# A change to a kernel

A Trainium2 kernel in raw Bass. Each change is traced through the code before it is run; then its result is given, and at the end why.

## The inputs

From the reference program:

~~~python
kernel_name = 'mk_sandwich_d1_jaxref_r4_7fc7d1'
_drawn_inputs = setup_inputs
def setup_inputs(seed: int=0):
    np.random.seed(seed)
    _w = jnp.asarray
    def _L0_attn_setup():
        import jax, jax.numpy as jnp
        import numpy as np
        B, S, D = (2, 512, 256)
        H = 16
        HD = D // H
        SCALE = HD ** (-0.5)
        key = jax.random.key(seed)
        ks = jax.random.split(key, 9)
        init = lambda k, shape: jax.random.normal(k, shape, dtype=jnp.float32) * (1.0 / np.sqrt(shape[-1]))
        return {'x': jax.random.normal(ks[0], (B, S, D), dtype=jnp.float32), 'wq': init(ks[1], (D, D)), 'bq': jnp.zeros((D,), jnp.float32), 'wk': init(ks[2], (D, D)), 'bk': jnp.zeros((D,), jnp.float32), 'wv': init(ks[3], (D, D)), 'bv': jnp.zeros((D,), jnp.float32), 'wo': init(ks[4], (D, D)), 'bo': jnp.zeros((D,), jnp.float32)}
    _L0_attn_in = _L0_attn_setup()
    def _L0_ffn_setup():
        import jax, jax.numpy as jnp
        import numpy as np
        TOP_K = 2
        key = jax.random.key(seed)
        ks = jax.random.split(key, 6)
        B, S, D, E = (8, 1024, 256, 8)
        s = 1.0 / np.sqrt(D)
        return {'x': jax.random.normal(ks[0], (B, S, D), dtype=jnp.float32), 'Wr': jax.random.normal(ks[1], (D, E), dtype=jnp.float32) * s, 'br': jnp.zeros((E,), dtype=jnp.float32), 'W1': jax.random.normal(ks[2], (E, D, D), dtype=jnp.float32) * s, 'b1': jnp.zeros((E, D), dtype=jnp.float32), 'W2': jax.random.normal(ks[3], (E, D, D), dtype=jnp.float32) * s, 'b2': jnp.zeros((E, D), dtype=jnp.float32)}
    _L0_ffn_in = _L0_ffn_setup()
    _d = {'L0_attn_x': _L0_attn_in['x'], 'L0_attn_wq': _L0_attn_in['wq'], 'L0_attn_bq': _L0_attn_in['bq'], 'L0_attn_wk': _L0_attn_in['wk'], 'L0_attn_bk': _L0_attn_in['bk'], 'L0_attn_wv': _L0_attn_in['wv'], 'L0_attn_bv': _L0_attn_in['bv'], 'L0_attn_wo': _L0_attn_in['wo'], 'L0_attn_bo': _L0_attn_in['bo'], 'L0_ffn_Wr': _L0_ffn_in['Wr'], 'L0_ffn_br': _L0_ffn_in['br'], 'L0_ffn_W1': _L0_ffn_in['W1'], 'L0_ffn_b1': _L0_ffn_in['b1'], 'L0_ffn_W2': _L0_ffn_in['W2'], 'L0_ffn_b2': _L0_ffn_in['b2']}
    _x0 = _d['L0_attn_x']
    _d['L0_attn_x'] = jax.random.normal(jax.random.fold_in(jax.random.key(seed), 1), (4, 2048, 256), dtype=_x0.dtype)
    del _x0
    return _d
def setup_inputs(seed=0):
    import zlib
    import numpy as np
    out = dict(_drawn_inputs(seed))
    spreads = {'L0_attn_bq': (0.0, 0.1),
     'L0_attn_bk': (0.0, 0.1),
     'L0_attn_bv': (0.0, 0.1),
     'L0_attn_bo': (0.0, 0.1),
     'L0_ffn_br': (0.0, 0.1),
     'L0_ffn_b1': (0.0, 0.1),
     'L0_ffn_b2': (0.0, 0.1)}
    factors = {}
    for name, (base, spread) in spreads.items():
        noise = np.random.default_rng([zlib.crc32(name.encode()), seed]).standard_normal(out[name].shape)
        drawn = base * np.exp(spread * noise) if base else spread * noise
        out[name] = jnp.asarray(drawn.astype(out[name].dtype))
    for name, factor in factors.items():
        out[name] = (out[name] * factor).astype(out[name].dtype)
    return out
~~~

## The kernel

This version passes the check below. Parts that the changes do not touch are left out, as marked.

~~~python
from contextlib import ExitStack
import concourse.bass as bass
from concourse import mybir
F32 = mybir.dt.float32
BF16 = mybir.dt.bfloat16
I32 = mybir.dt.int32
ALU = mybir.AluOpType
ACT = mybir.ActivationFunctionType
AX = mybir.AxisListType
P = 128
B, S, D = 4, 2048, 256
H, HD = 16, 16
E = 8
KD = D // P
CH = 512
TT = CH // P
NC = S // CH
NT = S // P
HG = 4
NG = H // HG
VW = 32
EPS = 1e-5
SCALE = float(HD) ** -0.5
NEG = -1e30
SLOTS = [(0, 0), (0, 1), (1, 0), (0, 2), (1, 1), (2, 0)]
KR = HD * len(SLOTS)
class Chain:
    def __init__(self, eng, sem, base):
        self.eng, self.sem, self.base, self.n = eng, sem, base, 0
# ... lines 30 to 34 left out
LN_MARKS = 4
class LayerNorm:
    def __init__(self, nc, sb, name):
        self.nc = nc
        self.stats = sb(name + "_stats", [P, TT, 6], F32)
        self.tmp = sb(name + "_tmp", [P, 4, TT], F32)
        self.mean = sb(name + "_mean", [P, TT], F32)
        self.var = sb(name + "_var", [P, TT], F32)
        self.std = sb(name + "_std", [P, TT], F32)
        self.rstd = sb(name + "_rstd", [P, TT], F32)
    def variance(self, chain, src, var_done):
        v, st, tmp = self.nc.vector, self.stats, self.tmp
        for t in range(TT):
            last = v.bn_stats(st[:, t, :], src[:, t])
        chain.mark(last)
        chain.wait()
        v.tensor_tensor(tmp[:, 0, :], st[:, :, 1], st[:, :, 4], ALU.subtract)
        v.tensor_tensor(tmp[:, 1, :], st[:, :, 2], st[:, :, 5], ALU.add)
        chain.mark(v.tensor_tensor(tmp[:, 2, :], st[:, :, 1], st[:, :, 4], ALU.add))
        chain.wait()
        v.scalar_tensor_tensor(out=tmp[:, 3, :], in0=tmp[:, 0, :], scalar=float(D // 4), in1=tmp[:, 0, :],
                               op0=ALU.mult, op1=ALU.mult)
        chain.mark(v.tensor_scalar(self.mean[:, :], tmp[:, 2, :], 0.5, None, ALU.mult))
        chain.wait()
        v.tensor_tensor(self.var[:, :], tmp[:, 3, :], tmp[:, 1, :], ALU.add).then_inc(var_done, 1)
    def root(self, eps, std_done):
        self.nc.scalar.activation(self.std[:, :], self.var[:, :], ACT.Sqrt, bias=eps[:, 0:1],
                                  scale=1.0 / D).then_inc(std_done, 1)
    def normalise(self, chain, src, dst):
        v = self.nc.vector
        chain.mark(v.reciprocal(self.rstd[:, :], self.std[:, :]))
        chain.wait()
        for t in range(TT):
            last = v.tensor_scalar(dst[:, t], src[:, t], self.mean[:, t:t + 1], self.rstd[:, t:t + 1],
                                   ALU.subtract, ALU.mult)
        return last
class Constants:
    IDENT, EPS_SET, BUILT = 2, 3, 6 + E
    LOADS = 4
    def __init__(self, nc, ctx):
        def sb(name, shape, dt):
            return ctx.enter_context(nc.sbuf_tensor(name, shape, dt))
        self.nc = nc
        self.ident = sb("ident", [P, P], F32)
        self.identb = sb("identb", [P, P], BF16)
        self.above = sb("above", [P, P], BF16)
        self.eps = sb("eps", [P, 1], F32)
        self.place = sb("place", [1, E], F32)
        self.wo = sb("wo", [P, KD, D], F32)
        self.bo = sb("bo", [P, D], F32)
        self.wr = sb("wr", [P, KD, E], F32)
        self.br = sb("br", [1, E], F32)
        self.set = ctx.enter_context(nc.semaphore("const_set"))
        self.loaded = ctx.enter_context(nc.semaphore("const_loaded"))
    def build_first(self, pool):
        self.nc.gpsimd.memset(self.ident[:, :], 0.0).then_inc(self.set, 1)
        pool.wait_ge(self.set, 1)
        self.nc.gpsimd.affine_select(out=self.ident[:, :], in_=self.ident[:, :], compare_op=ALU.not_equal,
                                     fill=1.0, base=0, pattern=[[-1, P]], channel_multiplier=1
                                     ).then_inc(self.set, 1)
        self.nc.gpsimd.memset(self.eps[:, :], EPS).then_inc(self.set, 1)
    def build_rest(self, pool):
        self.nc.gpsimd.memset(self.above[:, :], 0.0).then_inc(self.set, 1)
        pool.wait_ge(self.set, 4)
        self.nc.gpsimd.tensor_copy(self.identb[:, :], self.ident[:, :]).then_inc(self.set, 1)
        self.nc.gpsimd.affine_select(out=self.above[:, :], in_=self.above[:, :], compare_op=ALU.is_ge, fill=NEG,
                                     base=0, pattern=[[-1, P]], channel_multiplier=1).then_inc(self.set, 1)
        for e in range(E):
            pool.wait_ge(self.set, 6 + e)
            self.nc.gpsimd.memset(self.place[:, e:e + 1], float(e - E)).then_inc(self.set, 1)
    def load(self, sp, ins):
        sp.dma_start(self.wo[:, :], ins["wo"].rearrange("(k p) n -> p k n", p=P)).then_inc(self.loaded, 16)
        sp.dma_start(self.wr[:, :], ins["wr"].rearrange("(k p) n -> p k n", p=P)).then_inc(self.loaded, 16)
        sp.dma_start(self.bo[:, :], ins["bo"].partition_broadcast(P)).then_inc(self.loaded, 16)
        sp.dma_start(self.br[:, :], ins["br"].unsqueeze(0)).then_inc(self.loaded, 16)
class Groups:
    LOADS = 2 * len(SLOTS) + 2
    def __init__(self, nc, ctx, qk_scr, v_scr):
        self.nc, self.qk_scr, self.v_scr = nc, qk_scr, v_scr
        self.qT = ctx.enter_context(nc.sbuf_tensor("g_qT", [P, 2, HG, S], BF16))
        self.kT = ctx.enter_context(nc.sbuf_tensor("g_kT", [P, 2, HG, S], BF16))
        self.vS = ctx.enter_context(nc.sbuf_tensor("g_v", [P, 2, NT, HG * VW], F32))
        self.loaded = [ctx.enter_context(nc.semaphore(f"g_loaded{p}")) for p in range(2)]
    def write_ones(self, done):
        self.nc.gpsimd.memset(self.kT[KR:KR + 1, :, :, :], 1.0).then_inc(done, 1)
    def load(self, sp, at, g):
        for t, buf in enumerate((self.qT, self.kT)):
            for s, slot in enumerate(SLOTS):
                sp.dma_start(buf[s * HD:(s + 1) * HD, g],
                             self.qk_scr[t, slot[t], bass.ds(at * HG * HD, HG * HD), :]
                             .rearrange("(h d) n -> d h n", d=HD)).then_inc(self.loaded[g], 16)
        for t in range(0, NT, NT // 2):
            sp.dma_start(self.vS[:, g, t:t + NT // 2], self.v_scr[bass.ds(at, 1), t * P:(t + NT // 2) * P]
                         .rearrange("a (t p) n -> p (a t) n", p=P)).then_inc(self.loaded[g], 16)
def stage_a(nc, ins, qk_scr, v_scr, consts, groups, shared):
    with ExitStack() as ctx:
        def sb(name, shape, dt):
            return ctx.enter_context(nc.sbuf_tensor(name, shape, dt))
        def pb(name, shape, dt):
            return ctx.enter_context(nc.psum_tensor(name, shape, dt))
        def sem(name):
            return ctx.enter_context(nc.semaphore(name))
# ... lines 137 to 140 left out
        bvb = sb("a_bv", [P, D], F32)
        room = 2 * TT * D
        x_sb, xn = (shared[:, i * room:(i + 1) * room].rearrange("p (b t d) -> p b t d", b=2, t=TT) for i in range(2))
        xT = shared[:, 2 * room:3 * room].rearrange("p (b k n) -> p b k n", b=2, k=KD)
        full, rest = (shared[:, i * room:(i + 1) * room].rearrange("p (i n) -> p i n", i=2 * KD) for i in (3, 4))
        parts = sb("a_parts", [P, 2, 2 * KD, 3, CH], BF16)
        v_sb = sb("a_v", [P, 2, TT, H * VW], F32)
        ln = LayerNorm(nc, sb, "a_ln")
        psT = pb("a_psT", [P, KD, CH], F32)
        psQK = pb("a_psQK", [P, 2 * KD, CH], F32)
        psV = pb("a_psV", [P, TT, D], F32)
        w_ld = sem("a_w_ld")
        x_ld = [sem(f"a_x_ld{p}") for p in range(2)]
# ... lines 154 to 166 left out
        v_done = sem("a_v_done")
        chunk_done = sem("a_chunk_done")
        stored = [sem(f"a_stored{p}") for p in range(2)]
        STORES = 2 * KD + NG
        x_t = ins["x"].rearrange("b (c t p) d -> (b c) p t d", p=P, t=TT)
        block = ctx.enter_context(nc.Block())
        def batches(eng, body):
            with eng.Fori(0, B - 1) as b:
                body(b, False)
            body(B - 1, True)
        @block.sync
        def _(sp):
            sp.dma_start(x_sb[:, 0], x_t[0]).then_inc(x_ld[0], 16)
            for i, name in enumerate(("wq", "wk", "wv")):
                sp.dma_start(w[:, i], ins[name].rearrange("(k p) n -> p k n", p=P)).then_inc(w_ld, 16)
            with nc.allow_non_contiguous_dma(reason="512 words of bias"):
                for i, name in enumerate(("bq", "bk")):
                    sp.dma_start(bqk[:, i], ins[name].rearrange("(k p) -> p k", p=P)).then_inc(w_ld, 16)
            sp.dma_start(bvb[:, :], ins["bv"].partition_broadcast(P)).then_inc(w_ld, 16)
            sp.dma_start(x_sb[:, 1], x_t[1]).then_inc(x_ld[1], 16)
            def body(b, last):
                for c in range(NC):
                    n = b * NC + c
                    p = c % 2
                    if not (last and c >= NC - 3):
                        sp.wait_ge(xn_done, n + 2)
                        load_x(n + 3, 1 - p)
                    sp.wait_ge(chunk_done, n + 1 + 1)
                    for t in range(2):
                        for m in range(KD):
                            sp.dma_start(qk_scr[t, :, bass.ds(b * D + m * P, P), c * CH:(c + 1) * CH]
                                         .rearrange("s p n -> p s n"),
                                         parts[:, p, t * KD + m]).then_inc(stored[p], 16)
                    for g in range(NG):
                        sp.dma_start(v_scr[bass.ds(b * NG + g, 1), c * CH:(c + 1) * CH, :]
                                     .rearrange("a (t p) n -> p (a t) n", p=P),
                                     v_sb[:, p, :, g * HG * VW:(g + 1) * HG * VW]).then_inc(stored[p], 16)
                    if last and c == 0:
                        for q in range(2):
                            sp.wait_ge(stored[q], 16 + 16 * STORES * NC // 2)
                        groups.load(sp, 0, 0)
            def load_x(n, p):
                sp.dma_start(x_sb[:, p], x_t[bass.ds(n, 1)].rearrange("a p t d -> p (a t) d")).then_inc(x_ld[p], 16)
            sp.wait_ge(xn_done, 1)
            load_x(2, 0)
            batches(sp, body)
            for p in range(2):
                sp.wait_ge(stored[p], 16 + 16 * STORES * B * NC // 2)
            consts.load(sp, ins)
        @block.gpsimd
        def _(pool):
            consts.build_first(pool)
            nc.gpsimd.memset(v_sb[:, :, :, :], 0.0).then_inc(v_set, 1)
            pool.wait_ge(v_set, 1)
            nc.gpsimd.memset(v_sb[:, :, :, :].rearrange("p b t (h e) -> p (b t h) e", e=VW)[:, :, HD:HD + 1],
                             1.0).then_inc(v_set, 1)
            pool.wait_ge(v_set, 2)
            groups.write_ones(v_set)
            pool.wait_ge(v_set, 3)
            consts.build_rest(pool)
        @block.vector
        def _(v):
            def variance(b, c):
                chain = Chain(v, chain_s, (b * NC + c) * LN_MARKS)
                v.wait_ge(x_ld[c % 2], (b * 2 + c // 2 + 1) * 16)
                ln.variance(chain, x_sb[:, c % 2], var_done)
                return chain
            def normalise(chain, b, c):
                v.wait_ge(std_done, b * NC + c + 1)
                ln.normalise(chain, x_sb[:, c % 2], xn[:, c % 2]).then_inc(xn_done, 1)
            def body(b, last):
                for c in range(NC):
                    n = b * NC + c
                    p = c % 2
                    after = (b, c + 2) if c + 2 < NC else None if last else (b + 1, c + 2 - NC)
                    if after:
                        chain = variance(*after)
                    v.wait_ge(chunk_done, n + 1)
                    v.wait_ge(hi_done, n + 1)
                    nc.vector.tensor_tensor(rest[:, :, :], full[:, :, :], parts[:, p, :, 0],
                                            ALU.subtract).then_inc(rest_done, 1)
                    if after:
                        normalise(chain, *after)
                    v.wait_ge(mid_done, n + 1)
                    nc.vector.tensor_tensor(parts[:, p, :, 2], rest[:, :, :], parts[:, p, :, 1], ALU.subtract)
                    v.wait_ge(v_done, n + 1)
                    for t in range(0, TT, 2):
                        ins_ = nc.vector.tensor_tensor(
                            v_sb[:, p, t:t + 2].rearrange("p t (h e) -> p t h e", e=VW)[:, :, :, 0:HD],
                            psV[:, t:t + 2].rearrange("p t (h e) -> p t h e", e=HD),
                            bvb[:, :].rearrange("p (h e) -> p h e", e=HD).unsqueeze(1).to_broadcast([P, 2, H, HD]),
                            ALU.add)
                    ins_.then_inc(chunk_done, 1)
            normalise(variance(0, 0), 0, 0)
            normalise(variance(0, 1), 0, 1)
            v.wait_ge(v_set, 2)
            v.wait_ge(w_ld, 6 * 16)
            nc.vector.tensor_scalar(bqs[:, :], bqk[:, 0], SCALE, None, ALU.mult).then_inc(b_scaled, 1)
            batches(v, body)
        @block.scalar
        def _(act):
            def root(b, c):
                act.wait_ge(var_done, b * NC + c + 1)
                ln.root(consts.eps, std_done)
            def copy_xT(b, c):
                act.wait_ge(turned, b * NC + c + 1)
                nc.scalar.copy(xT[:, c % 2], psT[:, :, :]).then_inc(xT_done, 1)
            def body(b, last):
                for c in range(NC):
                    n = b * NC + c
                    p = c % 2
                    after = None if last and c == NC - 1 else (b, c + 1) if c + 1 < NC else (b + 1, 0)
                    for i in range(2 * KD):
                        act.wait_ge(qk_done, n * 2 * KD + i + 1)
                        t, m = divmod(i, KD)
                        nc.scalar.activation(full[:, i], psQK[:, i], ACT.Identity,
                                             bias=bqs[:, m:m + 1] if t == 0 else bqk[:, 1, m:m + 1],
                                             scale=SCALE if t == 0 else 1.0).then_inc(full_s, 1)
                    if after:
                        copy_xT(*after)
                    act.wait_ge(stored[p], 16 + (b * 2 + c // 2) * 16 * STORES)
                    act.wait_ge(full_s, (n + 1) * 2 * KD)
                    nc.scalar.copy(parts[:, p, :, 0], full[:, :, :]).then_inc(hi_done, 1)
                    if c + 2 < NC:
                        root(b, c + 2)
                    elif not last:
                        root(b + 1, c + 2 - NC)
                    act.wait_ge(rest_done, n + 1)
                    nc.scalar.copy(parts[:, p, :, 1], rest[:, :, :]).then_inc(mid_done, 1)
            act.wait_ge(consts.set, consts.EPS_SET)
            for p in range(2):
                act.sem_inc(stored[p], 16)
            root(0, 0)
            root(0, 1)
            copy_xT(0, 0)
            act.wait_ge(b_scaled, 1)
            batches(act, body)
        @block.tensor
        def _(pe):
            def turn(b, c):
                pe.wait_ge(xn_done, b * NC + c + 1)
                for k in range(KD):
                    for t in range(TT):
                        ins_ = nc.tensor.transpose(psT[:, k, t * P:(t + 1) * P], xn[:, c % 2, t, k * P:(k + 1) * P],
                                                   ident[:, :])
                ins_.then_inc(turned, 1)
            def body(b, last):
                for c in range(NC):
                    n = b * NC + c
                    p = c % 2
                    pe.wait_ge(xT_done, n + 1)
                    for i in range(2 * KD):
                        t, m = divmod(i, KD)
                        for k in range(KD):
                            ins_ = nc.tensor.matmul(psQK[:, i], w[:, t, k, m * P:(m + 1) * P], xT[:, p, k],
                                                    start=(k == 0), stop=(k == KD - 1))
                        ins_.then_inc(qk_done, 1)
                    if c + 1 < NC:
                        turn(b, c + 1)
                    elif not last:
                        turn(b + 1, 0)
                    pe.wait_ge(chunk_done, n + 1)
                    for t in range(TT):
                        for k in range(KD):
                            ins_ = nc.tensor.matmul(psV[:, t], xT[:, p, k, t * P:(t + 1) * P], w[:, 2, k],
                                                    start=(k == 0), stop=(k == KD - 1))
                    ins_.then_inc(v_done, 1)
            pe.wait_ge(consts.set, consts.IDENT)
            pe.wait_ge(w_ld, 6 * 16)
            pe.sem_inc(chunk_done, 1)
            turn(0, 0)
            batches(pe, body)
GK = sum(TT * (c + 1) for c in range(NC))
BK = 2 * GK
KEY_STEPS = [(g, c, kt) for g in range(2) for c in range(NC) for kt in range(TT * (c + 1))]
PV_LAG = 2
BANKS = 3
PBUF = 4
NPAIR = B * NG // 2
CHUNKS = 2 * NC
SLOTS_OF_STEP = 3
# ... lines 348 to 368 left out
MAX_JOBS = max_jobs()
# ... lines 370 to 389 left out
def pair_jobs(done, until, even=None):
# ... lines 391 to 415 left out
QUICK = 1.2
MARGIN = 3
# ... lines 418 to 420 left out
LEAD = next(n for n in range(len(MAX_JOBS)) if in_time(pair_jobs(n, n + len(MAX_JOBS))))
N_LEAD = sum(x[1] == 0 for x in MAX_JOBS[:LEAD])
BODY_JOBS = pair_jobs(LEAD, LEAD + len(MAX_JOBS))
FIRST = next(n for n in range(LEAD + 1) if in_time(pair_jobs(n, LEAD + len(MAX_JOBS), BODY_JOBS)))
FIRST_JOBS = pair_jobs(FIRST, LEAD + len(MAX_JOBS), BODY_JOBS)
LEAD_JOBS = [x for x in MAX_JOBS[:FIRST] if x[1] == 0]
LAST_JOBS = pair_jobs(LEAD, len(MAX_JOBS))
N_BODY = sum(len(slot) for slots in BODY_JOBS for slot in slots)
assert N_BODY % BANKS == 0 and BK % PBUF == 0
def stage_b(nc, consts, groups, ctx_all):
    with ExitStack() as ctx:
        def sb(name, shape, dt):
            return ctx.enter_context(nc.sbuf_tensor(name, shape, dt))
        def pb(name, shape, dt):
            return ctx.enter_context(nc.psum_tensor(name, shape, dt))
        def sem(name):
            return ctx.enter_context(nc.semaphore(name))
# ... lines 438 to 459 left out
        LOADS = Groups.LOADS
        block = ctx.enter_context(nc.Block())
        def pairs(eng, body):
            body(0, FIRST_JOBS, False)
            with eng.Fori(1, NPAIR - 1) as it:
                body(it, BODY_JOBS, False)
            body(NPAIR - 1, LAST_JOBS, True)
# ... lines 467 to 469 left out
        def _(sp):
            def place_max(q, g, c, r):
                sp.wait_ge(ring_free, r + 1)
                for h in range(HG):
                    sp.dma_start(qT[KR:KR + 1, g % 2, h, c * CH:(c + 1) * CH].rearrange("o (q n) -> o q n", n=P),
                                 nmT[h * TT:(h + 1) * TT, c % 2, :]).then_inc(nm_ld[g % 2][c], 16)
            def body(it, steps, last):
                i = len(LEAD_JOBS) if steps is FIRST_JOBS else N_LEAD
                for j, slots in enumerate(steps):
                    for job in sum(slots, []):
                        if job[0] == "turn_max":
                            place_max(*job[1:], it * N_BODY + i)
                        i += 1
                    if j == GK + PV_LAG + 1 and not last:
                        sp.wait_ge(pv_done, it * BK + GK + PBUF)
                        groups.load(sp, it * 2 + 2, 0)
                if not last:
                    sp.wait_ge(pv_done, it * BK + BK + PBUF)
                    groups.load(sp, it * 2 + 3, 1)
            groups.load(sp, 1, 1)
            for r, job in enumerate(LEAD_JOBS):
                if job[0] == "turn_max":
                    place_max(*job[1:], r)
            pairs(sp, body)
        @block.gpsimd
        def _(pool):
            def body(it, steps, last):
                for j, (g, c, kt) in enumerate(KEY_STEPS):
                    i = kt - TT * c
                    if i >= 0:
                        pool.wait_ge(exp_done, it * 2 * BK + 2 * (j + 1) + 2)
                        pool.sem_inc(stood, 1)
                        tile = prob[:, j % PBUF, :, i * P:(i + 1) * P]
                        nc.gpsimd.affine_select(out=tile, in_=tile, compare_op=ALU.is_ge, fill=0.0, base=0,
                                                pattern=[[0, HG], [1, P]], channel_multiplier=-1
                                                ).then_inc(masked, 1)
            pairs(pool, body)
# ... lines 507 to 542 left out
            def body(it, steps, last):
                i = len(LEAD_JOBS) if steps is FIRST_JOBS else N_LEAD
                for slots in steps:
                    for job in sum(slots, []):
                        do(job, it * N_BODY + i, i % BANKS, it)
                        i += 1
# ... lines 549 to 553 left out
        def _(act):
            def body(it, steps, last):
                for j in range(BK + PV_LAG):
                    if j < BK:
                        g, c, kt = KEY_STEPS[j]
                        off = max(0, kt - TT * c) * P
                        act.wait_ge(pv_done, it * BK + j + 1 - PBUF + PBUF)
                        for s in range(2):
                            act.wait_ge(scored, it * 2 * BK + 2 * j + s + 1)
                            nc.scalar.activation(prob[:, j % PBUF, 2 * s:2 * s + 2, off:CH],
                                                 psS[:, 2 * s:2 * s + 2, off:CH], ACT.Exp).then_inc(exp_done, 1)
                    s = j - PV_LAG
                    if s >= 0 and ends_chunk(s):
                        g, c, _ = KEY_STEPS[s]
                        x = chunk_index(it, g, c)
                        act.wait_ge(pv_done, it * BK + s + 1 + PBUF)
                        act.wait_ge(out_turned, x - 1 + 2)
                        nc.scalar.copy(outT[:, c % 2], psO[:, :]).then_inc(out_copied, 1)
            act.sem_inc(exp_done, 2)
            act.sem_inc(out_copied, 1)
            pairs(act, body)
        @block.tensor
        def _(pe):
# ... lines 577 to 604 left out
            def body(it, steps, last):
                i = len(LEAD_JOBS) if steps is FIRST_JOBS else N_LEAD
                for j, slots in enumerate(steps):
                    for s in range(SLOTS_OF_STEP):
                        if s < 2 and j < BK:
                            g, c, kt = KEY_STEPS[j]
                            off = max(0, kt - TT * c) * P
                            if kt == 0 and s == 0:
                                pe.wait_ge(nm_ld[g][c], (it + 1) * 16 * HG)
                            pe.wait_ge(exp_done, it * 2 * BK + 2 * j + s - 1 + 2)
                            for h in (2 * s, 2 * s + 1):
                                ins_ = nc.tensor.matmul(psS[:, h, off:CH], kT[0:KR + 1, g, h, kt * P:(kt + 1) * P],
                                                        qT[0:KR + 1, g, h, c * CH + off:(c + 1) * CH],
                                                        start=True, stop=True)
                            ins_.then_inc(scored, 1)
                        jj = j - PV_LAG
                        if s == 2 and 0 <= jj < BK:
                            g, c, kt = KEY_STEPS[jj]
                            off = max(0, kt - TT * c) * P
                            if kt >= TT * c:
                                diag = sum(1 for (_, c2, k2) in KEY_STEPS[:jj + 1] if k2 >= TT * c2)
                                pe.wait_ge(masked, it * (2 * NT) + diag)
                            else:
                                pe.wait_ge(exp_done, it * 2 * BK + 2 * (jj + 1) + 2)
                            if kt == 0:
                                pe.wait_ge(out_copied, chunk_index(it, g, c) + 1)
                            for h in range(HG):
                                ins_ = nc.tensor.matmul(psO[h * VW:(h + 1) * VW, off:CH],
                                                        vS[:, g, kt, h * VW:(h + 1) * VW],
                                                        prob[:, jj % PBUF, h, off:CH],
                                                        start=(kt == 0), stop=(kt == TT * (c + 1) - 1))
                            ins_.then_inc(pv_done, 1)
                        for job in slots[s]:
                            do(job, it * N_BODY + i, i % BANKS, it)
                            i += 1
            pe.wait_ge(consts.set, consts.BUILT)
            pe.sem_inc(pv_done, PBUF)
            for r, job in enumerate(LEAD_JOBS):
                do(job, r, r % BANKS, 0)
            pairs(pe, body)
def wait_for(eng, sem, count):
    if not (isinstance(count, int) and count <= 0):
        eng.wait_ge(sem, count)
def stage_c(nc, ins, consts, ctx_all, out):
    with ExitStack() as ctx:
        def sb(name, shape, dt):
            return ctx.enter_context(nc.sbuf_tensor(name, shape, dt))
        def pb(name, shape, dt):
            return ctx.enter_context(nc.psum_tensor(name, shape, dt))
        def sem(name):
            return ctx.enter_context(nc.semaphore(name))
        ident, wo, wr, place = consts.ident, consts.wo, consts.wr, consts.place
        x_sb = sb("c_x", [P, 2, TT, D], F32)
        cc = sb("c_cc", [P, 2, KD, TT, P], F32)
        ccT = sb("c_ccT", [P, KD, CH], F32)
        attn = sb("c_attn", [P, TT, D], F32)
        x1 = sb("c_x1", [P, NC, TT, D], F32)
# ... lines 662 to 679 left out
        psA = pb("c_psA", [P, TT, D], F32)
        psH = pb("c_psH", [P, 2, CH], F32)
        psO = pb("c_psO", [P, TT, D], F32)
        x_ld = [sem(f"c_x_ld{p}") for p in range(2)]
        cc_ld = [sem(f"c_cc_ld{p}") for p in range(2)]
        ctx_turned = sem("c_ctx_turned")
        ccT_done = sem("c_ccT_done")
        a_done = sem("c_a_done")
# ... lines 688 to 708 left out
        out_done = sem("c_out_done")
        stored = [sem(f"c_stored{p}") for p in range(2)]
        W_LOADS = 4
        x_t = ins["x"].rearrange("b (c t p) d -> (b c) p t d", p=P, t=TT)
        out_t = out.rearrange("b (c t p) d -> (b c) p t d", p=P, t=TT)
        block = ctx.enter_context(nc.Block())
        def ahead(b, c, k):
            b, c = b + (c + k) // NC, (c + k) % NC
            n = b * NC + c
            return None if isinstance(n, int) and not 0 <= n < B * NC else (b, c, n)
        def steps(eng, step):
            for c in range(NC):
                step(-1, c)
            with eng.Fori(0, B - 1) as b:
                for c in range(NC):
                    step(b, c)
            for c in range(NC):
                step(B - 1, c)
        def to_route(b, c):
            if isinstance(b, int) and b == -1:
                return 0 if c == NC - 2 else None
            return b + 1 if c == NC - 1 and not (isinstance(b, int) and b == B - 1) else None
        @block.sync
        def _(sp):
            def load_x(n, p):
                sp.dma_start(x_sb[:, p], x_t[bass.ds(n, 1)].rearrange("a p t d -> p (a t) d")).then_inc(x_ld[p], 16)
            def chosen_experts():
                return [sp.value_load(chosen[0:1, i:i + 1], min_val=0, max_val=E - 1) for i in range(2)]
            def load_w1(b):
                sp.wait_ge(idx_done, b + 1)
                sp.sem_inc(stood, 1)
                e = chosen_experts()
                if not (isinstance(b, int) and b == 0):
                    sp.wait_ge(gelu_done, b * NC * 2 * KD + 2)
                for i in range(2):
                    sp.dma_start(w1e[:, i], ins["w1"][bass.ds(e[i], 1)].rearrange("a (k p) n -> p (a k) n", p=P)
                                 ).then_inc(w1_ld, 16)
                    with nc.allow_non_contiguous_dma(reason="256 words of bias"):
                        sp.dma_start(b1e[:, i], ins["b1"][bass.ds(e[i], 1)].rearrange("a (k p) -> p (a k)", p=P)
                                     ).then_inc(w1_ld, 16)
            def load_w2(b):
                sp.wait_ge(o_read, b * NC + 1)
                sp.sem_inc(stood, 1)
                e = chosen_experts()
                for i in range(2):
                    sp.dma_start(w2e[:, i], ins["w2"][bass.ds(e[i], 1)].rearrange("a (k p) n -> p (a k) n", p=P)
                                 ).then_inc(w2_ld, 16)
                    sp.dma_start(b2e[:, i], ins["b2"][bass.ds(e[i], 1)].rearrange("a d -> (a d)")
                                 .partition_broadcast(P)).then_inc(w2_ld, 16)
            def step(b, c):
                new = ahead(b, c, 4)
                if new and not (isinstance(b, int) and new[2] < 2):
                    sp.wait_ge(x1_done, new[2] - 1)
                    load_x(new[2], new[1] % 2)
                if to_route(b, c) is not None:
                    load_w1(to_route(b, c))
                if ahead(b, c, 0):
                    if c == 0:
                        load_w2(b)
                    n = b * NC + c
                    sp.wait_ge(out_done, n + 1)
                    sp.dma_start(out_t[bass.ds(n, 1)].rearrange("a p t d -> p (a t) d"), out_sb[:, c % 2]
                                 ).then_inc(stored[c % 2], 16)
            for n in range(2):
                load_x(n, n)
            steps(sp, step)
            for p in range(2):
                sp.wait_ge(stored[p], 16 + 16 * B * NC // 2)
        @block.gpsimd
        def _(pool):
            def load_ctx(b, c):
                for k in range(KD):
                    pool.dma_start(cc[:, c % 2, k], ctx_all[:, bass.ds((b * KD + k) * NT + c * TT, TT), :]
                                 ).then_inc(cc_ld[c % 2], 16)
            def step(b, c):
                new = ahead(b, c, 4)
                if new and not (isinstance(b, int) and new[2] < 2):
                    pool.wait_ge(ctx_turned, (new[2] - 1) * KD)
                    pool.sem_inc(stood, 1)
                    load_ctx(*new[:2])
            for n in range(2):
                load_ctx(0, n)
            steps(pool, step)
        @block.vector
        def _(v):
# ... lines 794 to 800 left out
            def add_attention(b, c, n):
                v.wait_ge(std_a, n + 1)
                ln_a.normalise(Chain(v, chain_a, n * LN_MARKS + LN_MARKS - 1), attn, attn).then_inc(norm_a, 1)
                v.wait_ge(norm_a, n + 1)
                v.wait_ge(x_ld[c % 2], (b * 2 + c // 2 + 1) * 16)
                nc.vector.tensor_tensor(x1[:, c], x_sb[:, c % 2], attn[:, :, :], ALU.add).then_inc(x1_done, 1)
                v.wait_ge(x1_done, n + 1)
                ln_x.variance(Chain(v, chain_x, n * LN_MARKS), x1[:, c], var_x)
# ... lines 809 to 856 left out
            def step(b, c):
                first = isinstance(b, int) and b == -1
                for k, part in ((2, normalise_x1), (1, route), (3, add_attention), (0, experts_end),
                                (4, take_projection), (2, route)):
                    which = ahead(b, c, k)
                    if part is route:
                        if to_route(b, c) is not None and (k == 2) == first:
                            route(to_route(b, c))
                    elif which:
                        part(*which)
# ... lines 867 to 873 left out
        def _(act):
            def copy_ctx(b, c, n):
                for k in range(KD):
                    act.wait_ge(ctx_turned, n * KD + k + 1)
                    nc.scalar.copy(ccT[:, k], psT[:, k]).then_inc(ccT_done, 1)
            def gelu(b, c, n):
                if c == 0:
                    act.wait_ge(w1_ld, (b + 1) * 16 * W_LOADS)
                for i in range(2 * KD):
                    e, m = divmod(i, KD)
                    act.wait_ge(h_done, n * 2 * KD + i + 1)
                    nc.scalar.activation(hT[:, e, m], psH[:, i % 2], ACT.Gelu, bias=b1e[:, e, m:m + 1]
                                         ).then_inc(gelu_done, 1)
            def root_x1(b, c, n):
                act.wait_ge(var_x, n + 1)
                ln_x.root(consts.eps, std_x)
            def copy_y(b, c, n):
                act.wait_ge(y_turned, n + 1)
                nc.scalar.copy(yT[:, :, c], psT[:, :, :]).then_inc(yT_done, 1)
            def root_attn(b, c, n):
                act.wait_ge(var_a, n + 1)
                ln_a.root(consts.eps, std_a)
            def root_ffn(b, c, n):
                act.wait_ge(var_f, n + 1)
                ln_f.root(consts.eps, std_f)
            def step(b, c):
                for k, part in ((0, gelu), (3, root_attn), (3, root_x1), (4, copy_ctx), (0, root_ffn), (2, copy_y)):
                    which = ahead(b, c, k)
                    if which:
                        part(*which)
            act.sem_inc(gelu_done, 2)
            steps(act, step)
        @block.tensor
        def _(pe):
            def turn_ctx(b, c, n):
                wait_for(pe, yT_done, n - 2)
                pe.wait_ge(cc_ld[c % 2], (b * 2 + c // 2 + 1) * 16 * KD)
                for k in range(KD):
                    for t in range(TT):
                        ins_ = nc.tensor.transpose(psT[:, k, t * P:(t + 1) * P], cc[:, c % 2, k, t], ident[:, :])
                    ins_.then_inc(ctx_turned, 1)
            def project(b, c, n):
                pe.wait_ge(ccT_done, (n + 1) * KD)
                wait_for(pe, a_read, n)
                if c == 3:
                    pe.wait_ge(idx_done, b + 1)
                for t in range(TT):
                    for k in range(KD):
                        ins_ = nc.tensor.matmul(psA[:, t], ccT[:, k, t * P:(t + 1) * P], wo[:, k],
                                                start=(k == 0), stop=(k == KD - 1))
                ins_.then_inc(a_done, 1)
            def turn_y(b, c, n):
                pe.wait_ge(y_done, n + 1)
                for k in range(KD):
# ... lines 928 to 940 left out
            def hidden(b, c, n):
# ... lines 942 to 944 left out
                for i in range(2 * KD):
                    e, m = divmod(i, KD)
                    pe.wait_ge(gelu_done, n * 2 * KD + i - 1 + 2)
                    for k in range(KD):
                        ins_ = nc.tensor.matmul(psH[:, i % 2], w1e[:, e, k, m * P:(m + 1) * P], yT[:, k, c],
                                                start=(k == 0), stop=(k == KD - 1))
                    ins_.then_inc(h_done, 1)
            def outer(b, c, n):
                if c == 0:
                    pe.wait_ge(w2_ld, (b + 1) * 16 * W_LOADS)
                pe.wait_ge(o_read, n + 1)
                for t in range(TT):
                    for i in range(2 * KD):
# ... lines 958 to 960 left out
                        ins_ = nc.tensor.matmul(psO[:, t], hT[:, e, m, t * P:(t + 1) * P], w2e[:, e, m],
                                                start=(i == 0), stop=(i == 2 * KD - 1))
                ins_.then_inc(o_done, 1)
            def step(b, c):
                first = isinstance(b, int) and b == -1
                for k, part in ((0, hidden), (1, score_experts), (0, outer), (4, turn_ctx), (2, turn_y),
                                (4, project), (2, score_experts)):
                    which = ahead(b, c, k)
                    if part is score_experts:
                        if to_route(b, c) is not None and (k == 2) == first:
                            score_experts(to_route(b, c), to_route(b, c) * NC)
                    elif which:
                        part(*which)
            pe.wait_ge(consts.loaded, 16 * consts.LOADS)
            steps(pe, step)
def program(nc, ins, out):
    qk_scr = nc.dram_tensor("qk_parts", (2, 3, B * D, S), BF16, kind="Internal").ap()
    v_scr = nc.dram_tensor("v_ones", (B * NG, S, HG * VW), F32, kind="Internal").ap()
    with ExitStack() as outer:
        shared = outer.enter_context(nc.sbuf_tensor("shared", [P, B * KD * NT * P], F32))
        ctx_all = shared[:, :].rearrange("p (n d) -> p n d", d=P)
        consts = Constants(nc, outer)
        with ExitStack() as ctx:
            groups = Groups(nc, ctx, qk_scr, v_scr)
            stage_a(nc, ins, qk_scr, v_scr, consts, groups, shared)
            stage_b(nc, consts, groups, ctx_all)
        stage_c(nc, ins, consts, ctx_all, out)
_NAMES = {"x": "L0_attn_x", "wq": "L0_attn_wq", "bq": "L0_attn_bq", "wk": "L0_attn_wk", "bk": "L0_attn_bk",
          "wv": "L0_attn_wv", "bv": "L0_attn_bv", "wo": "L0_attn_wo", "bo": "L0_attn_bo", "wr": "L0_ffn_Wr",
          "br": "L0_ffn_br", "w1": "L0_ffn_W1", "b1": "L0_ffn_b1", "w2": "L0_ffn_W2", "b2": "L0_ffn_b2"}
def kernel(**inputs):
# ... lines 992 to 997 left out
    for short, name in _NAMES.items():
        a = _np.ascontiguousarray(inputs[name])
        arrays[f"in_{name}"] = a
        aps[short] = nc.dram_tensor(f"in_{name}", a.shape, _mybir.dt.from_np(a.dtype), kind="ExternalInput").ap()
    out = nc.dram_tensor("out_0", (B, S, D), F32, kind="ExternalOutput").ap()
# ... lines 1003 to 1006 left out
~~~

## The check

Each version is built for the chip and then run in the instruction-level simulator with its race detector on. The run must end, and the outputs must be finite and agree with the reference within bounds. A version can fail by a data race, a semaphore race, a deadlock, NaN or inf, wrong values, a read of memory that it has not written, or a refusal by the build. The simulator fills memory that was never written with NaN and refuses most reads of bytes that still belong to an earlier tile.

## Change 1, to the kernel above

~~~diff
--- before.py
+++ after.py
@@ -107,6 +107,26 @@
         sp.dma_start(self.wr[:, :], ins["wr"].rearrange("(k p) n -> p k n", p=P)).then_inc(self.loaded, 16)
         sp.dma_start(self.bo[:, :], ins["bo"].partition_broadcast(P)).then_inc(self.loaded, 16)
         sp.dma_start(self.br[:, :], ins["br"].unsqueeze(0)).then_inc(self.loaded, 16)
+class Chunks:
+    def __init__(self, nc, ctx, ins, ctx_all):
+        self.ctx_all = ctx_all
+        self.x_t = ins["x"].rearrange("b (c t p) d -> (b c) p t d", p=P, t=TT)
+        self.x_sb = ctx.enter_context(nc.sbuf_tensor("c_x", [P, 2, TT, D], F32))
+        self.cc = ctx.enter_context(nc.sbuf_tensor("c_cc", [P, 2, KD, TT, P], F32))
+        self.x_ld = [ctx.enter_context(nc.semaphore(f"c_x_ld{p}")) for p in range(2)]
+        self.first_ld = ctx.enter_context(nc.semaphore("c_first_ld"))
+        self.cc_ld = [ctx.enter_context(nc.semaphore(f"c_cc_ld{p}")) for p in range(2)]
+    def load_x(self, eng, n, p):
+        eng.dma_start(self.x_sb[:, p], self.x_t[bass.ds(n, 1)].rearrange("a p t d -> p (a t) d")
+                      ).then_inc(self.x_ld[p], 16)
+    def load_ctx(self, eng, b, c, done):
+        for k in range(KD):
+            eng.dma_start(self.cc[:, c % 2, k], self.ctx_all[:, bass.ds((b * KD + k) * NT + c * TT, TT), :]
+                          ).then_inc(done, 16)
+    def load_first(self, eng):
+        for n in range(2):
+            self.load_ctx(eng, 0, n, self.first_ld)
+            self.load_x(eng, n, n)
 class Groups:
     LOADS = 2 * len(SLOTS) + 2
     def __init__(self, nc, ctx, qk_scr, v_scr):
@@ -143,8 +163,8 @@
         x_sb, xn = (shared[:, i * room:(i + 1) * room].rearrange("p (b t d) -> p b t d", b=2, t=TT) for i in range(2))
         xT = shared[:, 2 * room:3 * room].rearrange("p (b k n) -> p b k n", b=2, k=KD)
         full, rest = (shared[:, i * room:(i + 1) * room].rearrange("p (i n) -> p i n", i=2 * KD) for i in (3, 4))
+        v_sb = shared[:, 5 * room:5 * room + 2 * TT * H * VW].rearrange("p (b t n) -> p b t n", b=2, t=TT)
         parts = sb("a_parts", [P, 2, 2 * KD, 3, CH], BF16)
-        v_sb = sb("a_v", [P, 2, TT, H * VW], F32)
         ln = LayerNorm(nc, sb, "a_ln")
         psT = pb("a_psT", [P, KD, CH], F32)
         psQK = pb("a_psQK", [P, 2 * KD, CH], F32)
@@ -207,12 +227,12 @@
                         groups.load(sp, 0, 0)
             def load_x(n, p):
                 sp.dma_start(x_sb[:, p], x_t[bass.ds(n, 1)].rearrange("a p t d -> p (a t) d")).then_inc(x_ld[p], 16)
+            consts.load(sp, ins)
             sp.wait_ge(xn_done, 1)
             load_x(2, 0)
             batches(sp, body)
             for p in range(2):
                 sp.wait_ge(stored[p], 16 + 16 * STORES * B * NC // 2)
-            consts.load(sp, ins)
         @block.gpsimd
         def _(pool):
             consts.build_first(pool)
@@ -234,6 +254,15 @@
             def normalise(chain, b, c):
                 v.wait_ge(std_done, b * NC + c + 1)
                 ln.normalise(chain, x_sb[:, c % 2], xn[:, c % 2]).then_inc(xn_done, 1)
+            def add_v(n, p):
+                v.wait_ge(v_done, n + 1)
+                for t in range(0, TT, 2):
+                    ins_ = nc.vector.tensor_tensor(
+                        v_sb[:, p, t:t + 2].rearrange("p t (h e) -> p t h e", e=VW)[:, :, :, 0:HD],
+                        psV[:, t:t + 2].rearrange("p t (h e) -> p t h e", e=HD),
+                        bvb[:, :].rearrange("p (h e) -> p h e", e=HD).unsqueeze(1).to_broadcast([P, 2, H, HD]),
+                        ALU.add)
+                return ins_
             def body(b, last):
                 for c in range(NC):
                     n = b * NC + c
@@ -242,21 +271,19 @@
                     if after:
                         chain = variance(*after)
                     v.wait_ge(chunk_done, n + 1)
+                    if last and c == NC - 1:
+                        add_v(n, p)
                     v.wait_ge(hi_done, n + 1)
                     nc.vector.tensor_tensor(rest[:, :, :], full[:, :, :], parts[:, p, :, 0],
                                             ALU.subtract).then_inc(rest_done, 1)
                     if after:
                         normalise(chain, *after)
                     v.wait_ge(mid_done, n + 1)
-                    nc.vector.tensor_tensor(parts[:, p, :, 2], rest[:, :, :], parts[:, p, :, 1], ALU.subtract)
-                    v.wait_ge(v_done, n + 1)
-                    for t in range(0, TT, 2):
-                        ins_ = nc.vector.tensor_tensor(
-                            v_sb[:, p, t:t + 2].rearrange("p t (h e) -> p t h e", e=VW)[:, :, :, 0:HD],
-                            psV[:, t:t + 2].rearrange("p t (h e) -> p t h e", e=HD),
-                            bvb[:, :].rearrange("p (h e) -> p h e", e=HD).unsqueeze(1).to_broadcast([P, 2, H, HD]),
-                            ALU.add)
-                    ins_.then_inc(chunk_done, 1)
+                    low = nc.vector.tensor_tensor(parts[:, p, :, 2], rest[:, :, :], parts[:, p, :, 1], ALU.subtract)
+                    if last and c == NC - 1:
+                        low.then_inc(chunk_done, 1)
+                    else:
+                        add_v(n, p).then_inc(chunk_done, 1)
             normalise(variance(0, 0), 0, 0)
             normalise(variance(0, 1), 0, 1)
             v.wait_ge(v_set, 2)
@@ -427,7 +454,7 @@
 LAST_JOBS = pair_jobs(LEAD, len(MAX_JOBS))
 N_BODY = sum(len(slot) for slots in BODY_JOBS for slot in slots)
 assert N_BODY % BANKS == 0 and BK % PBUF == 0
-def stage_b(nc, consts, groups, ctx_all):
+def stage_b(nc, consts, groups, chunks, ctx_all):
     with ExitStack() as ctx:
         def sb(name, shape, dt):
             return ctx.enter_context(nc.sbuf_tensor(name, shape, dt))
@@ -491,6 +518,7 @@
                 if job[0] == "turn_max":
                     place_max(*job[1:], r)
             pairs(sp, body)
+            chunks.load_first(sp)
         @block.gpsimd
         def _(pool):
             def body(it, steps, last):
@@ -645,7 +673,7 @@
 def wait_for(eng, sem, count):
     if not (isinstance(count, int) and count <= 0):
         eng.wait_ge(sem, count)
-def stage_c(nc, ins, consts, ctx_all, out):
+def stage_c(nc, ins, consts, chunks, out):
     with ExitStack() as ctx:
         def sb(name, shape, dt):
             return ctx.enter_context(nc.sbuf_tensor(name, shape, dt))
@@ -654,8 +682,7 @@
         def sem(name):
             return ctx.enter_context(nc.semaphore(name))
         ident, wo, wr, place = consts.ident, consts.wo, consts.wr, consts.place
-        x_sb = sb("c_x", [P, 2, TT, D], F32)
-        cc = sb("c_cc", [P, 2, KD, TT, P], F32)
+        x_sb, cc, x_ld, cc_ld = chunks.x_sb, chunks.cc, chunks.x_ld, chunks.cc_ld
         ccT = sb("c_ccT", [P, KD, CH], F32)
         attn = sb("c_attn", [P, TT, D], F32)
         x1 = sb("c_x1", [P, NC, TT, D], F32)
@@ -680,8 +707,6 @@
         psA = pb("c_psA", [P, TT, D], F32)
         psH = pb("c_psH", [P, 2, CH], F32)
         psO = pb("c_psO", [P, TT, D], F32)
-        x_ld = [sem(f"c_x_ld{p}") for p in range(2)]
-        cc_ld = [sem(f"c_cc_ld{p}") for p in range(2)]
         ctx_turned = sem("c_ctx_turned")
         ccT_done = sem("c_ccT_done")
         a_done = sem("c_a_done")
@@ -709,7 +734,6 @@
         out_done = sem("c_out_done")
         stored = [sem(f"c_stored{p}") for p in range(2)]
         W_LOADS = 4
-        x_t = ins["x"].rearrange("b (c t p) d -> (b c) p t d", p=P, t=TT)
         out_t = out.rearrange("b (c t p) d -> (b c) p t d", p=P, t=TT)
         block = ctx.enter_context(nc.Block())
         def ahead(b, c, k):
@@ -730,8 +754,6 @@
             return b + 1 if c == NC - 1 and not (isinstance(b, int) and b == B - 1) else None
         @block.sync
         def _(sp):
-            def load_x(n, p):
-                sp.dma_start(x_sb[:, p], x_t[bass.ds(n, 1)].rearrange("a p t d -> p (a t) d")).then_inc(x_ld[p], 16)
             def chosen_experts():
                 return [sp.value_load(chosen[0:1, i:i + 1], min_val=0, max_val=E - 1) for i in range(2)]
             def load_w1(b):
@@ -759,7 +781,7 @@
                 new = ahead(b, c, 4)
                 if new and not (isinstance(b, int) and new[2] < 2):
                     sp.wait_ge(x1_done, new[2] - 1)
-                    load_x(new[2], new[1] % 2)
+                    chunks.load_x(sp, new[2], new[1] % 2)
                 if to_route(b, c) is not None:
                     load_w1(to_route(b, c))
                 if ahead(b, c, 0):
@@ -769,25 +791,17 @@
                     sp.wait_ge(out_done, n + 1)
                     sp.dma_start(out_t[bass.ds(n, 1)].rearrange("a p t d -> p (a t) d"), out_sb[:, c % 2]
                                  ).then_inc(stored[c % 2], 16)
-            for n in range(2):
-                load_x(n, n)
             steps(sp, step)
             for p in range(2):
                 sp.wait_ge(stored[p], 16 + 16 * B * NC // 2)
         @block.gpsimd
         def _(pool):
-            def load_ctx(b, c):
-                for k in range(KD):
-                    pool.dma_start(cc[:, c % 2, k], ctx_all[:, bass.ds((b * KD + k) * NT + c * TT, TT), :]
-                                 ).then_inc(cc_ld[c % 2], 16)
             def step(b, c):
                 new = ahead(b, c, 4)
                 if new and not (isinstance(b, int) and new[2] < 2):
                     pool.wait_ge(ctx_turned, (new[2] - 1) * KD)
                     pool.sem_inc(stood, 1)
-                    load_ctx(*new[:2])
-            for n in range(2):
-                load_ctx(0, n)
+                    chunks.load_ctx(pool, *new[:2], cc_ld[new[1] % 2])
             steps(pool, step)
         @block.vector
         def _(v):
@@ -897,7 +911,10 @@
                 act.wait_ge(var_f, n + 1)
                 ln_f.root(consts.eps, std_f)
             def step(b, c):
-                for k, part in ((0, gelu), (3, root_attn), (3, root_x1), (4, copy_ctx), (0, root_ffn), (2, copy_y)):
+                order = ((0, gelu), (3, root_attn), (3, root_x1), (4, copy_ctx), (0, root_ffn), (2, copy_y))
+                if isinstance(b, int) and b == -1:
+                    order = ((4, copy_ctx), (3, root_attn), (3, root_x1), (2, copy_y))
+                for k, part in order:
                     which = ahead(b, c, k)
                     if which:
                         part(*which)
@@ -907,7 +924,10 @@
         def _(pe):
             def turn_ctx(b, c, n):
                 wait_for(pe, yT_done, n - 2)
-                pe.wait_ge(cc_ld[c % 2], (b * 2 + c // 2 + 1) * 16 * KD)
+                if isinstance(b, int) and n < 2:
+                    pe.wait_ge(chunks.first_ld, 2 * 16 * KD)
+                else:
+                    pe.wait_ge(cc_ld[c % 2], (b * 2 + c // 2) * 16 * KD)
                 for k in range(KD):
                     for t in range(TT):
                         ins_ = nc.tensor.transpose(psT[:, k, t * P:(t + 1) * P], cc[:, c % 2, k, t], ident[:, :])
@@ -963,8 +983,10 @@
                 ins_.then_inc(o_done, 1)
             def step(b, c):
                 first = isinstance(b, int) and b == -1
-                for k, part in ((0, hidden), (1, score_experts), (0, outer), (4, turn_ctx), (2, turn_y),
-                                (4, project), (2, score_experts)):
+                order = ((0, hidden), (1, score_experts), (0, outer), (4, turn_ctx), (2, turn_y), (4, project))
+                if first:
+                    order = ((4, turn_ctx), (4, project), (2, turn_y), (2, score_experts))
+                for k, part in order:
                     which = ahead(b, c, k)
                     if part is score_experts:
                         if to_route(b, c) is not None and (k == 2) == first:
@@ -980,11 +1002,12 @@
         shared = outer.enter_context(nc.sbuf_tensor("shared", [P, B * KD * NT * P], F32))
         ctx_all = shared[:, :].rearrange("p (n d) -> p n d", d=P)
         consts = Constants(nc, outer)
+        chunks = Chunks(nc, outer, ins, ctx_all)
         with ExitStack() as ctx:
             groups = Groups(nc, ctx, qk_scr, v_scr)
             stage_a(nc, ins, qk_scr, v_scr, consts, groups, shared)
-            stage_b(nc, consts, groups, ctx_all)
-        stage_c(nc, ins, consts, ctx_all, out)
+            stage_b(nc, consts, groups, chunks, ctx_all)
+        stage_c(nc, ins, consts, chunks, out)
 _NAMES = {"x": "L0_attn_x", "wq": "L0_attn_wq", "bq": "L0_attn_bq", "wk": "L0_attn_wk", "bk": "L0_attn_bk",
           "wv": "L0_attn_wv", "bv": "L0_attn_bv", "wo": "L0_attn_wo", "bo": "L0_attn_bo", "wr": "L0_ffn_Wr",
           "br": "L0_ffn_br", "w1": "L0_ffn_W1", "b1": "L0_ffn_b1", "w2": "L0_ffn_W2", "b2": "L0_ffn_b2"}
~~~

### Trace

1. Hunks in order.
- New `Chunks`: `c_x`, `c_cc`, `x_ld`, `cc_ld` move to the outer stack, and `first_ld` is added.
- Stage A `v_sb` becomes a view of `shared`.
- `consts.load` moves ahead of the first wait of stage A's sync stream.
- Vector: `add_v` is factored out. For the last chunk it runs before the `hi_done` wait, and `low` carries `chunk_done`.
- Stage B sync: `chunks.load_first(sp)` comes after the pairs.
- Stage C: its own first loads are gone, and later loads go through `chunks`.
- ACT and PE prologue orders change, and `turn_ctx` gets new counts.

2. Does the `v_sb` view fit and stay clear of its neighbours? `room` = 2*4*256 = 2048 words. Views 0 to 4 end at 10240. `v_sb` takes 2*4*512 = 4096 words, ending at 14336 of 4*2*16*128 = 16384. It is disjoint from `x_sb`, `xn`, `xT`, `full` and `rest`. The Pool memset and the ones at column 16 write it under `v_set`, and Vector waits `v_set` 2 before the first add. Stage B overwrites `shared` only after sync has waited `stored[p]` for every store of stage A and the block has ended. This closes.

3. Space. In stage A the chunks add 2*8192 = 16384 bytes per partition, and the removed `a_v` was 16384 bytes, so the sum does not move. Stage C only moves its buffers outward. Stage B grows by 16384. `shared` 65536, constants 4228, chunks 16384 and groups 81920 make 168068 bytes. The stage B allocations are left out, so that total cannot be formed.

4. Moved constants. `wo`, `wr`, `bo` and `br` are separate outer buffers. Their four DMAs give `loaded` 64, and PE in stage C waits `16 * consts.LOADS` = 64. The printed stages A and B never read them. Closed by that wait.

5. The last stage A chunk: b = 3, c = 3, n = 15, p = 1. Vector now runs `v.wait_ge(chunk_done, n + 1)` (16), then `add_v(15, 1)`, which waits `v_done` 16 and writes `v_sb[:, 1]`. Only afterwards comes `v.wait_ge(hi_done, n + 1)`. What kept this write behind the DMAs still reading `v_sb[:, 1]` for n = 13?

Those stores are `sp.dma_start(v_scr[...], v_sb[:, p, ...]).then_inc(stored[p], 16)`, four per chunk beside four of `parts`, so STORES = 8. In the old order Vector's write came after `hi_done` 16. ACT increments that after `act.wait_ge(stored[p], 16 + (b * 2 + c // 2) * 16 * STORES)`, which for n = 15 is 16 + 7*128 = 912. The seven odd chunks are 1, 3, ..., 13, so the old route covered n = 13 exactly.

6. Does another route give that order now? Waits before the write:
- `chunk_done` 16: one from PE's seed and 15 from Vector, the last after n = 14. Before that one Vector had waited `hi_done` 15, so ACT had waited `stored[0]`, which covers n = 12 and the other even chunks. The other parity is untouched.
- `hi_done` 14, seen at n = 13: ACT had waited `stored[1]` at 16 + 6*128 = 784, covering odd chunks up to 11 only.
- `v_done` 16: PE waited `xT_done` 16 and `chunk_done` 16. ACT issues `copy_xT` for chunk 15 inside its n = 14 trip, before that trip's `stored[0]` wait, so it carries nothing about chunk 13.
- `x_ld` and `xn_done`: no new variance or normalise belongs to n = 15, and the earlier ones carry nothing about chunk 13's stores.
- Sync: it issues the stores of 13 and goes on to 14. Its `stored[q]` wait at c = 0 of the last batch is 16 + 16*8*2 = 272, the first batch only. Its final waits come later.

So Vector has seen neither the `stored[1]` completion of chunk 13 nor anything else that orders the DMA reads. The Trainium skill, "DMA: Bandwidth & Descriptors", says the completion semaphore is what a kernel author has to order against a DMA, so issue order on sync's queue does not help. Finding: a write to `v_sb[:, 1]` that nothing orders after the DMA reads of the same bytes.

7. Is the early trip taken on earlier chunks? For n = 14 and in the Fori, `last and c == NC - 1` is false, so `add_v` follows `hi_done` and `mid_done` as before. Only n = 15 is exposed, and it runs in every execution. The data of 15 itself reaches sync properly: `low.then_inc(chunk_done, 1)` comes after the adds on Vector, and sync waits 17.

8. `load_first`. `first_ld` gets 2*2*16 = 64, equal to the wait `2 * 16 * KD`. Chunk 2 waits `cc_ld[0]` (0*2+1)*32 = 32, its only load so far. Chunk 4 comes from the Fori at b + 1 = 1, giving 2*32 = 64, after the loads of 2 and 4. The chunk 15 wait on `cc_ld[1]` is 7*32, for chunks 3, 5, ..., 15. Counts agree. The DMAs read `ctx_all` rows of batch 0, written in the first two pairs by lines left out. Sync has waited `pv_done` past later pairs and `ring_free` in the last pair. The exact writer increments are not printed, so nothing is rested on them. Later writes go to rows from 32 on, disjoint from 0 to 7 and 16 to 23.

9. Prologue orders. The dropped k = 0 parts have n < 0, where `ahead` gives None. `score_experts` at k = 2 ran only when `first`, so dropping it elsewhere changes nothing. Step 2 on PE: `turn_ctx(2)`, `project(2)` waits `ccT_done` 6, then `turn_y(0)`. ACT issues `copy_ctx(2)` first, needing only `turn_ctx(2)`. `psT` is thus read before `turn_y` rewrites it. Step 3: `project(3)` waits `idx_done` 1, from the route of Vector's step 2, whose scores PE issued at the end of its step 2; ACT's `copy_y(0)` ends its own step 2. No cycle appears in the printed lines.

10. Weighing. The unseen stage B sizes and writers leave small doubts. The lost `hi_done` guard on `v_sb[:, 1]` for chunk 15 is printed in full and is present on every schedule. It comes in stage A, before stage B or C is reached. Even if the stores usually finish in time and the values come out right, the race detector has an unordered DMA read and Vector write of the same SBUF bytes. A data race is the forecast.

Verdict before the run: it fails with a data race (chance of passing: 5 in 100).

### Result

The version failed with a data race.

~~~text
RaceCondition: Single-core race (core 0)
WRITE(shared) without proper synchronization with prior op READ(shared) that updates a_stored1 to 864, but this WRITE only waited on a_stored1 >= 784. The prior op is SDMA packets on HWDGE queue of SP (qSPDynamicHW) engines 0,1,2,3,4,5,6,7,8,9,10,11,12,13,14,15 (#148 on engine 0).
Prior Instruction I-311 :  SP DMACopy out=[dt.float32@v_ones_set+3211264:[[128, 128], [16384, 4], [1, 128]]] in=[dt.float32@shared_set+12288:[[16384, 128], [512, 4], [1, 128]]] queue=qSPDynamicHW mode=Copy oob_is_err=True cce_op=AluOpType.bypass single_packet=False ant_dge_precooked=True  update:S[a_stored1]+=16
Current Instruction I-679 : DVE TensorTensor wait:S[a_v_done]>=16 out=[dt.float32@shared_set+12288:[[16384, 128], [32, 32], [1, 16]]] in=[dt.float32@a_psV_set:[[1024, 128], [1, 512]], dt.float32@a_bv_set:[[256, 128], [0, 2], [1, 256]]] op=AluOpType.add 
~~~

## Trying a fix

Steps 5 and 6 found this fault. I-311 is the g = 0 store of chunk 13: four `parts` stores raise `a_stored1` from 784 to 848, and this one reaches 864. I-679 is chunk 15's early add at offset 12288. The repair must supply a wait for 912.

~~~diff
--- before.py
+++ after.py
@@ -273,4 +273,5 @@
                     v.wait_ge(chunk_done, n + 1)
                     if last and c == NC - 1:
+                        v.wait_ge(stored[p], 16 + (b * 2 + c // 2) * 16 * STORES)
                         add_v(n, p)
                     v.wait_ge(hi_done, n + 1)
~~~

Vector now waits for 16 + 7 * 128 = 912, every odd store through chunk 13, before its early add. Chunk 15's stores follow `low` and `chunk_done` 17, hence this wait, so the count stays exact and no cycle forms: chunk 13's stores need only `chunk_done` 15. Space is unchanged. The remaining risk is a hidden fault in `load_first` or stage C's new orders, which the first run never reached; that risk is moderate. Chance of passing: 80 in 100.

The patched version passed the check.

The run confirms that one wait for 912 cures the race and that the whole program passes in the simulator; it was not run on a chip. The early add keeps its place before `hi_done` and gives up only its freedom from chunk 13's stores. Placing it after `hi_done` would also order it, but would take back the move.

## Why change 1 failed

A compute engine's write must be ordered after the completion of any earlier DMA that reads the same bytes, here by its completion increment, directly or through another engine's wait. The Trainium skill, "DMA: Bandwidth & Descriptors", names that semaphore as the author's ordering. Before the change the adds stood after `hi_done` 16, which ACT gives only behind its own wait on `stored[1]`. On a chip a late DMA read would put chunk 15's values into chunk 13's rows of `v_scr`; whether it happens depends on timing (not run).

The trace in hindsight. Steps 5 and 6 decided it and hold when recounted: they name the overwritten half and the lost `hi_done` route. The patched version, one wait away from the failing one, settles for the simulator the doubts left open in steps 8 and 9: the stage B writers of `ctx_all`, and the new prologue orders. Steps 3 and 8 touched left-out lines and said so. Step 9 claimed no cycle only for the printed lines, but it took the `idx_done` increment from `route`, whose body is left out, as are `score_experts` and part of `turn_y`.

To carry over. When a write into a double-buffered tile is moved above a semaphore wait, check whether that wait also carried, through another engine, the completion of DMA stores still reading that half, and count the store semaphore for the special last trip.
